# A change to a kernel

A Trainium2 kernel in Tile. Each change is traced through the code before it is run; then its result is given, and at the end why.

## The inputs

From the reference program:

~~~python
kernel_name = 'mk_adaln_ffn_d1_seqx_r4_6cd185'
~~~

The reference program's inputs, by name, type and shape:

~~~text
x: float32 [64, 64, 1024]
itok_B_0_15: int32 [64]
L0_cond_weights: float32 [16, 64, 64]
L0_ffn_qweight: int32 [1024, 768]
L0_ffn_weight_scale: float32 [1024, 1]
L0_ffn_weight_zero_point: float32 [1024, 1]
L0_ffn_bias: float32 [1024]
~~~

## The kernel

This version passes the check below.

~~~python
from contextlib import ExitStack
import concourse.bass as bass
import concourse.tile as tile
from concourse import mybir
from concourse.bass import ds, ts
from concourse._compat import with_exitstack
F32 = mybir.dt.float32
F16 = mybir.dt.float16
BF = mybir.dt.bfloat16
I32 = mybir.dt.int32
U16 = mybir.dt.uint16
AF = mybir.ActivationFunctionType
ALU = mybir.AluOpType
AX = mybir.AxisListType
QUNIT = 2.0**-24
SUMS = 2.0**-13
LARGEST = 4.0
LEAST = 2.0**-100
EXPONENT = 0x7F800000
@with_exitstack
def adaln_ffn(ctx: ExitStack, tc: tile.TileContext, x, cond, cw, qw, ws, wz, bias, out):
    nc = tc.nc
    B, C, T = x.shape
    _, NK, D = cw.shape
    N = qw.shape[2]
    P = 128
    NP = B // 2
    NG = NP // 2
    KT = T // P
    LO, HI = slice(0, C), slice(C, P)
    WARM = 49
    xf = x.rearrange("(i j) c t -> (j c) i t", j=2)
    of = out.rearrange("(i j) c t -> (j c) i t", j=2)
    const = ctx.enter_context(tc.tile_pool(name="const", bufs=1))
    xp = ctx.enter_context(tc.tile_pool(name="xp", bufs=8))
    ap = ctx.enter_context(tc.tile_pool(name="ap", bufs=2))
    hp = ctx.enter_context(tc.tile_pool(name="hp", bufs=2))
    sp = ctx.enter_context(tc.tile_pool(name="sp", bufs=4))
    unpacking = ExitStack()
    qp = unpacking.enter_context(tc.tile_pool(name="qp", bufs=3))
    ps_s = ctx.enter_context(tc.tile_pool(name="ps_s", bufs=2, space=bass.MemoryType.PSUM))
    ps_o = [ctx.enter_context(tc.tile_pool(name="ps_a", bufs=1, space=bass.MemoryType.PSUM))]
    ctx.enter_context(tc.manual_schedule())
    ctx.enter_context(nc.allow_low_precision("bounds of magnitudes alone"))
    xts = {}
    def load_pair(p, ts_=slice(0, T)):
        g, i = divmod(p, 2)
        if g not in xts:
            xts[g] = xp.tile([P, 2, T], F32, name="xt")
        nc.sync.dma_start(xts[g][:, i, ts_], xf[:, p, ts_])
    def load_x(g):
        xts[g] = xp.tile([P, 2, T], F32, name="xt")
        nc.sync.dma_start(xts[g], xf[:, 2 * g : 2 * g + 2, :])
    qr = qp.tile([P, 4, N], U16, name="qr", bufs=1)
    qv = qw.rearrange("h (w p) n -> p h w n", p=P)
    def load_q(w, n=1):
        nc.sync.dma_start(qr[:, w : w + n, :], qv[:, w // 2, w % 2 : w % 2 + n, :])
    w32 = const.tile([P, NK, D], F32, name="w32")
    cb = const.tile([NK, B], I32, name="cb")
    zsb = const.tile([P, N], F32, name="zsb")
    zsc = const.tile([P, N], F32, name="zsc")
    scb = const.tile([P, N], F32, name="scb")
    bib = const.tile([P, N], F32, name="bib")
    nc.scalar.dma_start(cb, cond.partition_broadcast(NK))
    nc.sync.dma_start(w32, cw)
    load_pair(0, slice(0, T // 2))
    load_pair(0, slice(T // 2, T))
    load_pair(1)
    load_q(0)
    load_q(1)
    load_q(2, 2)
    load_pair(2)
    load_pair(3)
    nc.sync.dma_start(scb, ws.rearrange("n o -> (n o)").partition_broadcast(P))
    nc.sync.dma_start(zsb, wz.rearrange("n o -> (n o)").partition_broadcast(P))
    load_x(2)
    dummy = const.tile([P, P], BF, name="dummy")
    nc.vector.memset(dummy, 1.0)
    one = const.tile([P, 2], F32, name="one")
    nc.vector.memset(one, 0.0)
    nc.scalar.activation(one, one, AF.Copy, bias=1.0)
    wbd = const.tile([P, 2, P], F32, name="wbd")
    nc.gpsimd.memset(wbd, 0.0)
    ones = const.tile([P, P], BF, name="ones")
    nc.gpsimd.memset(ones, 0.0)
    for h in (LO, HI):
        nc.gpsimd.memset(ones[h, h], SUMS)
    all_ones = const.tile([P, P], BF, name="all_ones")
    nc.gpsimd.memset(all_ones, SUMS)
    half = const.tile([P, 2], F32, name="half")
    nc.gpsimd.memset(half, 0.0)
    for j, h in enumerate((LO, HI)):
        nc.gpsimd.memset(half[h, j : j + 1], 1.0)
    spread = const.tile([NK, P], BF, name="spread")
    nc.gpsimd.memset(spread, LARGEST)
    kio_i = const.tile([NK, 1], I32, name="kio_i")
    nc.gpsimd.iota(kio_i, pattern=[[0, 1]], base=0, channel_multiplier=1)
    kio = const.tile([NK, 1], F32, name="kio")
    nc.vector.tensor_copy(kio, kio_i)
    off = const.tile([P, P], I32, name="off")
    nc.gpsimd.iota(off, pattern=[[1, P]], base=0, channel_multiplier=-1)
    eye = const.tile([P, P], BF, name="eye")
    nc.vector.tensor_scalar(eye, off, 0, None, ALU.is_equal)
    def powers(sums, up, down, least=True):
        if least:
            nc.vector.tensor_scalar(sums, sums, LEAST, None, ALU.max)
        nc.vector.tensor_scalar(
            down.bitcast(I32), sums.bitcast(I32), EXPONENT, EXPONENT, ALU.bitwise_and, ALU.bitwise_xor
        )
        nc.vector.tensor_scalar(up.bitcast(I32), sums.bitcast(I32), EXPONENT, None, ALU.bitwise_and)
    q16 = const.tile([P, KT, N], U16, name="q16")
    qT = q16.bitcast(F16)
    def unpack(kt, n=1):
        w = kt if kt < 2 else kt - 2 if kt < 6 else kt - 4
        to, of_ = q16[:, kt : kt + n, :], qr[:, w : w + n, :]
        if kt in (2, 3, 6, 7):
            nc.vector.tensor_scalar(to, of_, 6 if kt < 4 else 8, 63, ALU.logical_shift_right, ALU.bitwise_and)
        else:
            nc.vector.tensor_scalar(to, of_, 63, None, ALU.bitwise_and)
    tab = const.tile([P, NK, 2, D], F16, name="tab")
    wup = const.tile([P, NK], F32, name="wup")
    wupb = const.tile([P, NP], F32, name="wupb")
    wdn = const.tile([P, NK], F32, name="wdn")
    wsc = qp.tile([P, NK, D], F32, name="wsc", bufs=1)
    wmx = const.tile([P, NK], BF, name="wmx")
    tmp = {}
    def weights_largest():
        nc.vector.tensor_reduce(wmx, w32, AX.X, ALU.max, apply_absolute_value=True)
    def weights_turn():
        pt = ps_s.tile([NK, P], F32, name="pt", tag="s")
        nc.tensor.matmul(pt, lhsT=wmx, rhs=eye, start=True, stop=True)
        tmp["pt"] = pt
    def weights_diagonal():
        most = const.tile([NK, 1], F32, name="most")
        nc.vector.tensor_reduce(most, tmp["pt"], AX.X, ALU.max)
        diag = const.tile([NK, NK], BF, name="diag")
        nc.vector.tensor_scalar(diag, eye[0:NK, 0:NK], most[:, 0:1], None, ALU.mult)
        tmp["diag"] = diag
    def weights_bounds():
        pw = ps_s.tile([P, NK], F32, name="pw", tag="s")
        nc.tensor.matmul(pw, lhsT=spread, rhs=tmp["diag"], start=True, stop=True)
        tmp["pw"] = pw
    def weights_powers():
        powers(tmp["pw"], wup, wdn)
    def weights_scaled():
        nc.vector.tensor_tensor(wsc, w32, wdn.unsqueeze(2).to_broadcast([P, NK, D]), ALU.mult)
    def weights_high():
        nc.scalar.copy(tab[:, :, 0, :], wsc)
    def weights_low():
        nc.vector.tensor_tensor(tab[:, :, 1, :], wsc, tab[:, :, 0, :], ALU.subtract)
    def weights_hot():
        hot = const.tile([NK, B], BF, name="hot")
        nc.vector.tensor_scalar(hot, cb, kio[:, 0:1], None, ALU.is_equal)
        up_k = const.tile([NK, NK], F32, name="up_k")
        nc.vector.tensor_tensor(up_k, wup[0:NK, :], eye[0:NK, 0:NK], ALU.mult)
        up_1 = const.tile([NK, 1], F32, name="up_1")
        nc.vector.tensor_reduce(up_1, up_k, AX.X, ALU.add)
        up_w = const.tile([NK, P], BF, name="up_w")
        nc.vector.tensor_scalar(up_w, spread, up_1[:, 0:1], None, ALU.mult)
        tmp["hot"] = up_w, hot
    def weights_of_batches():
        up_w, hot = tmp["hot"]
        pb_ = ps_s.tile([P, B], F32, name="pb_", tag="s")
        nc.tensor.matmul(pb_, lhsT=up_w, rhs=hot, start=True, stop=True)
        for j, h in enumerate((LO, HI)):
            nc.vector.tensor_scalar(
                wupb[h], pb_.rearrange("p (i j) -> p i j", j=2)[h, :, j], 1.0 / LARGEST, None, ALU.mult
            )
    wsts = {}
    conditions = {}
    def conditions_of(p, eng=nc.sync):
        conditions[p] = [
            eng.value_load(cb[0:1, 2 * p + j : 2 * p + j + 1], min_val=0, max_val=NK - 1) for j in range(2)
        ]
    def select_pair(p, eng=nc.sync):
        g, i = divmod(p, 2)
        if i == 0:
            wsts[g] = sp.tile([P, 2, 2, 2, D], F16, name="wst")
        if p not in conditions:
            conditions_of(p, eng)
        for j, k in enumerate(conditions[p]):
            to, of_ = wsts[g][:, i, :, j, :], tab[:, ds(k, 1), :, :].rearrange("p o a d -> p (o a) d")
            if eng is nc.sync:
                eng.dma_start(to, of_)
            else:
                eng.tensor_copy(to, of_)
    def select(g):
        for p in (2 * g, 2 * g + 1):
            select_pair(p)
    st = {}
    BOTH = slice(0, 2)
    def magnitudes(g, i):
        if g not in st:
            st[g] = {
                "l1": sp.tile([P, 2], BF, name="l1"),
                "u": sp.tile([P, 2], F32, name="u"),
                "hs": sp.tile([P, 2], F32, name="hs"),
                "xs": sp.tile([P, 2], F32, name="xs"),
                "up": sp.tile([P, 2], F32, name="up"),
                "down": sp.tile([P, 2], F32, name="down"),
                "hf": ap.tile([P, 2, T], F16, name="hf"),
                "lf": ap.tile([P, 2, T], F16, name="lf"),
                "xa": ap.tile([P, 2, 2, T], F16, name="xa"),
            }
        junk = ap.tile([P, T], BF, name="junk", bufs=1)
        nc.scalar.activation(junk, xts[g][:, i, :], AF.Abs, accum_out=st[g]["l1"][:, i : i + 1])
    def bounds(g, sl=BOTH):
        pl = ps_s.tile([P, 2], F32, name="pl", tag="s")
        nc.tensor.matmul(pl[:, sl], lhsT=ones, rhs=st[g]["l1"][:, sl], start=True, stop=True)
        st[g]["pl"] = pl
    def scales(g, sl=BOTH):
        powers(st[g]["pl"][:, sl], st[g]["up"][:, sl], st[g]["down"][:, sl])
    def unscales(g):
        nc.vector.scalar_tensor_tensor(st[g]["u"], st[g]["up"], 0.25 / QUNIT, wupb[:, 2 * g : 2 * g + 2], ALU.mult, ALU.mult)
    def scales_in_full(g):
        pl = st[g]["pl"]
        powers(pl, pl, st[g]["down"])
        nc.vector.scalar_tensor_tensor(st[g]["u"], pl, 0.25 / QUNIT, wupb[:, 2 * g : 2 * g + 2], ALU.mult, ALU.mult)
    ALL = slice(0, T)
    HALVES = [slice(0, T // 2), slice(T // 2, T)]
    def split_1(g, i, ts_=ALL, sums=None):
        nc.scalar.activation(
            st[g]["hf"][:, i, ts_],
            xts[g][:, i, ts_],
            AF.Copy,
            scale=st[g]["down"][:, i : i + 1],
            accum_out=st[g]["xs"][:, i : i + 1] if sums is None else sums,
        )
    def split_2(g, i, ts_=ALL):
        nc.vector.scalar_tensor_tensor(
            st[g]["lf"][:, i, ts_],
            xts[g][:, i, ts_],
            st[g]["down"][:, i : i + 1],
            st[g]["hf"][:, i, ts_],
            ALU.mult,
            ALU.subtract,
        )
    def stack_high(g, sl=BOTH, ts_=ALL):
        hf, xa = st[g]["hf"], st[g]["xa"]
        nc.sync.dma_start(xa[LO, sl, 0, ts_], hf[LO, sl, ts_])
        nc.sync.dma_start(xa[HI, sl, 1, ts_], hf[HI, sl, ts_])
    def stack_low(g, sl=BOTH, ts_=ALL):
        lf, xa = st[g]["lf"], st[g]["xa"]
        nc.sync.dma_start(xa[HI, sl, 0, ts_], lf[LO, sl, ts_])
        nc.sync.dma_start(xa[LO, sl, 1, ts_], lf[HI, sl, ts_])
    def sums_high(g):
        st[g]["xh"] = sp.tile([P, 2, 2], F16, name="xh")
        for j, h in enumerate((LO, HI)):
            nc.scalar.copy(st[g]["xh"][h, :, j], st[g]["xs"][h, :])
    def sums_low(g, eng):
        xs, xh = st[g]["xs"], st[g]["xh"]
        for j, (h, o) in enumerate(((LO, HI), (HI, LO))):
            if eng is not nc.scalar:
                eng.tensor_tensor(xh[o, :, j], xs[h, :], xh[h, :, j], ALU.subtract)
                continue
            for i in range(2):
                s = slice(i, i + 1)
                nc.scalar.activation(xh[o, s, j], xh[h, s, j], AF.Identity, bias=xs[h, s], scale=-1.0)
    def feature_sums(g):
        xh = st[g]["xh"]
        pu = ps_s.tile([P, 2, 2], F32, name="pu", tag="s")
        for i in range(2):
            for a in range(2):
                nc.tensor.matmul(
                    pu[:, i, :],
                    lhsT=wsts[g][:, i, a].rearrange("p j d -> p (j d)"),
                    rhs=xh[:, i, :],
                    start=(a == 0),
                    stop=(a == 1),
                )
        st[g]["pu"] = pu
    def unscale_sums(g):
        for j, h in enumerate((LO, HI)):
            nc.vector.scalar_tensor_tensor(
                st[g]["hs"][h, :], st[g]["pu"][h, :, j], QUNIT, st[g]["u"][h, :], ALU.mult, ALU.mult
            )
    xm = {}
    wm = const.tile([P, 2, 2], F32, name="wm")
    pb = const.tile([P, 2, 2, 2], BF, name="pb")
    st[0] = {n: const.tile([P, 2], F32, name=n + "0") for n in ("xs", "u", "hs")}
    updown = const.tile([P, 2, 2, 2], F32, name="updown")
    def early_select(p):
        for j, h in enumerate((LO, HI)):
            k = nc.gpsimd.value_load(cb[0:1, 2 * p + j : 2 * p + j + 1], min_val=0, max_val=NK - 1)
            nc.gpsimd.tensor_copy(wbd[h, p, h], w32[h, ds(k, 1), :].rearrange("p o d -> p (o d)"))
    def early_weights(p):
        wl = const.tile([P, 1], F32, name=f"wl{p}")
        nc.vector.tensor_reduce(wl, wbd[:, p, :], AX.X, ALU.max, apply_absolute_value=True)
        nc.vector.tensor_scalar(wm[:, p, :], half, wl[:, 0:1], None, ALU.mult)
    def early_sums(p):
        junk = ap.tile([P, T], BF, name="junk", bufs=1)
        nc.scalar.activation(junk, xts[0][:, p, :], AF.Copy, accum_out=st[0]["xs"][:, p : p + 1])
    def early_magnitudes(p, n, ts_, eng):
        xm[p, n] = const.tile([P, 1], F32, name=f"xm{p}{n}")
        if eng is nc.scalar:
            junk = ap.tile([P, T], BF, name="junk", bufs=1)
            nc.scalar.activation(junk[:, ts_], xts[0][:, p, ts_], AF.Abs, accum_out=xm[p, n])
        else:
            nc.vector.tensor_reduce(xm[p, n], xts[0][:, p, ts_], AX.X, ALU.max, apply_absolute_value=True)
    def early_rows(p, n):
        nc.vector.tensor_scalar(pb[:, p, n, :], wm[:, p, :], xm[p, n][:, 0:1], LEAST, ALU.mult, ALU.max)
    def early_bounds(p, parts):
        pl = ps_s.tile([P, 2], F32, name="pl", tag="s")
        for n in range(parts):
            nc.tensor.matmul(pl, lhsT=all_ones, rhs=pb[:, p, n, :], start=(n == 0), stop=(n == parts - 1))
        tmp["pl"] = pl
    def early_scales(p):
        powers(tmp["pl"], updown[:, p, 0, :], updown[:, p, 1, :], least=False)
    def early_unscales(p):
        for j, h in enumerate((LO, HI)):
            nc.vector.tensor_scalar(st[0]["u"][h, p : p + 1], updown[h, p, 0, j : j + 1], 0.5 / QUNIT, None, ALU.mult)
    def early_stage1(p, ph, kts=range(KT)):
        for kt in kts:
            nc.tensor.matmul(
                ph[:, kt % ph.shape[1], :, :], lhsT=xts[0][:, p, ts(kt, P)], rhs=wbd[:, p, :], start=True, stop=True
            )
    def early_high(p, ph, kts):
        if p not in hs_pair:
            hs_pair[p] = [hp.tile([P, KT, P], F16, name="hh"), hp.tile([P, KT, P], F16, name="hl")]
        for j, h in enumerate((LO, HI)):
            nc.scalar.activation(
                hs_pair[p][0][:, kts, h], ph[:, :, j, :], AF.Copy, scale=updown[:, p, 1, j : j + 1]
            )
    def early_low(p, ph, kts):
        hh, hl = hs_pair[p]
        for j, h in enumerate((LO, HI)):
            nc.vector.scalar_tensor_tensor(
                hl[:, kts, h], ph[:, :, j, :], updown[:, p, 1, j : j + 1], hh[:, kts, h], ALU.mult, ALU.subtract
            )
    def early_feature_sums(p):
        s = slice(p, p + 1)
        pu = ps_s.tile([P, 1], F32, name="pu", tag="s")
        nc.tensor.matmul(pu, lhsT=wbd[:, p, :], rhs=st[0]["xs"][:, s], start=True, stop=True)
        nc.vector.tensor_copy(st[0]["hs"][:, s], pu)
    def early_zero_points(p):
        g, i = divmod(p, 2)
        zt = ap.tile([P, N], F32, name="zt", bufs=3)
        nc.scalar.activation(zt, zsb, AF.Copy, scale=st[g]["hs"][:, i : i + 1])
        tmp["zt", p] = zt
    def early_out(p):
        g, i = divmod(p, 2)
        nc.vector.scalar_tensor_tensor(
            pos[p], pos[p], st[g]["u"][:, i : i + 1], tmp["zt", p], ALU.mult, ALU.subtract
        )
        tmp["res", p] = late.tile([P, N], F32, name=f"res{p}")
        nc.vector.tensor_tensor(tmp["res", p], pos[p], scb, ALU.mult)
    def early_add(p):
        g, i = divmod(p, 2)
        xt = xts[g][:, i, :]
        nc.gpsimd.tensor_tensor(xt, xt, tmp["res", p], ALU.add)
    hs_pair = {}
    def stage1(p):
        g, i = divmod(p, 2)
        ph = ps_o[2].tile([P, KT, 2, D], F32, name="ph")
        for kt in range(KT):
            for j in range(2):
                for a in range(2):
                    nc.tensor.matmul(
                        ph[:, kt, j, :],
                        lhsT=st[g]["xa"][:, i, j, ts(kt, P)],
                        rhs=wsts[g][:, i, a, j, :],
                        start=(a == 0),
                        stop=(a == 1),
                    )
        return ph.rearrange("p k j d -> p k (j d)")
    def stage1_high(p, ph, kts=slice(0, KT)):
        if p not in hs_pair:
            hs_pair[p] = [hp.tile([P, KT, P], F16, name="hh"), hp.tile([P, KT, P], F16, name="hl")]
        nc.scalar.copy(hs_pair[p][0][:, kts, :], ph[:, kts, :])
    def stage1_low(p, ph, kts=slice(0, KT)):
        hh, hl = hs_pair[p]
        nc.vector.tensor_tensor(hl[:, kts, :], ph[:, kts, :], hh[:, kts, :], ALU.subtract)
    pos = {}
    def products(po, p, kts, ks, cols, at):
        for kt in kts:
            for k in ks:
                for c, a in zip(cols, at):
                    nc.tensor.matmul(
                        po[:, a],
                        lhsT=hs_pair[p][k][:, kt, :],
                        rhs=qT[:, kt, c],
                        start=(kt == 0 and k == 0),
                        stop=(kt == KT - 1 and k == 1),
                    )
    BANKS = [slice(0, 512), slice(512, N)]
    def stage2_tiles(p, kts, ks=range(2)):
        if p not in pos:
            pos[p] = ps_o[p % 2].tile([P, N], F32, name="po", tag="po")
        products(pos[p], p, kts, ks, BANKS, BANKS)
    def stage2_bank(p, n, ks=range(2), kts=range(KT)):
        if p not in pos:
            pos[p] = ps_o[p % 2].tile([P, N], F32, name="po", tag="po")
        for k in ks:
            products(pos[p], p, kts, [k], [BANKS[n]], [BANKS[n]])
    def stage2(p):
        for n in range(2):
            stage2_bank(p, n)
    def add_bias(p):
        g, i = divmod(p, 2)
        xt = xts[g][:, i, :]
        nc.gpsimd.tensor_tensor(xt, xt, bib, ALU.add)
    def zero_points(p):
        g, i = divmod(p, 2)
        zt = ap.tile([P, N], F32, name="zt", bufs=3)
        nc.scalar.activation(zt, zsc, AF.Copy, scale=st[g]["hs"][:, i : i + 1])
        xt = xts[g][:, i, :]
        nc.gpsimd.tensor_tensor(xt, xt, zt, ALU.subtract)
    def scale_out(p, cols=slice(0, N), po=None):
        g, i = divmod(p, 2)
        po = pos[p][:, cols] if po is None else po
        nc.vector.scalar_tensor_tensor(po, po, st[g]["u"][:, i : i + 1], scb[:, cols], ALU.mult, ALU.mult)
    def accumulate(p, cols=slice(0, N), po=None):
        g, i = divmod(p, 2)
        po = pos[p][:, cols] if po is None else po
        nc.vector.tensor_tensor(xts[g][:, i, cols], po, xts[g][:, i, cols], ALU.add)
    def store(p, cols=slice(0, N)):
        g, i = divmod(p, 2)
        nc.sync.dma_start(of[:, p, cols], xts[g][:, i, cols])
    pc = ps_s.tile([P, P], F32, name="pc", tag="s")
    FIRST, SECOND = slice(0, 1), slice(1, 2)
    LOWER, UPPER = slice(0, KT // 2), slice(KT // 2, KT)
    for _ in range(WARM):
        nc.tensor.matmul(pc, lhsT=dummy, rhs=dummy, start=True, stop=True)
    early = ExitStack()
    ps_e = early.enter_context(tc.tile_pool(name="ps_e", bufs=2, space=bass.MemoryType.PSUM))
    ph0a, ph0b = [ps_e.tile([P, KT // 2, 2, D], F32, name="ph0") for _ in range(2)]
    ph1 = ps_e.tile([P, KT, 2, D], F32, name="ph1", bufs=1)
    HALF = [slice(0, T // 2), slice(T // 2, T)]
    early_select(0)
    early_select(1)
    for n in range(2, 6):
        conditions_of(n, nc.gpsimd)
    weights_largest()
    early_weights(0)
    early_magnitudes(0, 0, HALF[0], nc.scalar)
    early_stage1(0, ph0a, range(0, 4))
    early_magnitudes(0, 1, HALF[1], nc.vector)
    early_rows(0, 0)
    early_rows(0, 1)
    early_stage1(0, ph0b, range(4, 6))
    early_bounds(0, 2)
    early_stage1(0, ph0b, range(6, KT))
    early_scales(0)
    early_high(0, ph0a, LOWER)
    early_high(0, ph0b, UPPER)
    early_weights(1)
    unpack(0)
    early_stage1(1, ph1)
    weights_turn()
    unpack(1)
    early_low(0, ph0a, LOWER)
    stage2_tiles(0, range(0, 2), [0])
    weights_diagonal()
    early_magnitudes(1, 0, ALL, nc.scalar)
    weights_bounds()
    stage2_tiles(0, range(0, 2), [1])
    early_sums(0)
    unpack(2, 2)
    early_low(0, ph0b, UPPER)
    weights_powers()
    early_rows(1, 0)
    stage2_tiles(0, range(2, 3))
    early_bounds(1, 1)
    early_scales(1)
    stage2_tiles(0, range(3, 4))
    magnitudes(1, 0)
    early_high(1, ph1, slice(0, KT))
    unpack(4, 2)
    weights_scaled()
    stage2_tiles(0, range(4, 5))
    bounds(1, FIRST)
    unpack(6, 2)
    scales(1, FIRST)
    weights_high()
    stage2_tiles(0, range(5, KT))
    early_low(1, ph1, slice(0, KT))
    early.close()
    for n in ("b", "h"):
        ps_o.append(ctx.enter_context(tc.tile_pool(name="ps_" + n, bufs=1, space=bass.MemoryType.PSUM)))
    split_1(1, 0)
    stack_high(1, FIRST)
    split_2(1, 0)
    stack_low(1, FIRST)
    weights_low()
    unpacking.close()
    late = ctx.enter_context(tc.tile_pool(name="late", bufs=1))
    for n in range(2, 6):
        select_pair(n, nc.gpsimd)
    magnitudes(1, 1)
    stage2_tiles(1, range(0, 4), [0])
    early_feature_sums(0)
    bounds(1, SECOND)
    early_sums(1)
    early_unscales(0)
    scales(1, SECOND)
    split_1(1, 1)
    stack_high(1, SECOND)
    early_zero_points(0)
    stage2_tiles(1, range(0, 4), [1])
    split_2(1, 1)
    stack_low(1, SECOND)
    early_out(0)
    magnitudes(2, 0)
    load_x(3)
    nc.sync.dma_start(bib, bias.partition_broadcast(P))
    early_unscales(1)
    weights_hot()
    stage2_tiles(1, range(4, 7))
    ph = stage1(2)
    stage1_high(2, ph)
    magnitudes(2, 1)
    sums_high(1)
    sums_low(1, nc.gpsimd)
    stage2_tiles(1, range(7, KT))
    early_feature_sums(1)
    stage1_low(2, ph)
    stage2_bank(2, 0, [0], range(0, 6))
    bounds(2)
    scales(2)
    split_1(2, 0)
    stage2_bank(2, 0, [0], range(6, KT))
    weights_of_batches()
    stage2_bank(2, 0, [1])
    early_zero_points(1)
    split_1(2, 1)
    unscales(1)
    unscales(2)
    split_2(2, 0)
    stack_high(2, FIRST)
    stack_low(2, FIRST)
    feature_sums(1)
    unscale_sums(1)
    ph = stage1(3)
    stage1_high(3, ph)
    early_out(1)
    magnitudes(3, 0)
    sums_high(2)
    magnitudes(3, 1)
    early_zero_points(2)
    stage2_bank(2, 1)
    stage1_low(3, ph)
    sums_low(2, nc.vector)
    split_2(2, 1)
    stack_high(2, SECOND)
    stack_low(2, SECOND)
    nc.vector.tensor_tensor(zsc, zsb, scb, ALU.mult)
    load_x(4)
    early_zero_points(3)
    select(3)
    add_bias(4)
    add_bias(5)
    LATE = {5 + 2 * n: ((add_bias, early_add)[n % 2], n // 2) for n in range(8)}
    def window(p):
        g, i = divmod(p, 2)
        if p + 1 < NP:
            ph = stage1(p + 1)
        if i == 1 and g + 2 < NG:
            bounds(g + 2)
        if i == 1 and g + 1 < NG:
            feature_sums(g + 1)
        if p - 1 < 4:
            early_out(p - 1)
        else:
            scale_out(p - 1)
        if i == 1 and g + 2 < NG:
            scales_in_full(g + 2)
        if i == 1 and g + 1 < NG:
            unscale_sums(g + 1)
        if p + 1 < NP:
            stage1_high(p + 1, ph)
        if p - 1 >= 4:
            accumulate(p - 1)
            store(p - 1)
        if p + 1 < NP:
            stage1_low(p + 1, ph)
        if i == 0:
            if g + 3 < NG:
                load_x(g + 3)
            if g + 1 < NG:
                sums_high(g + 1)
                sums_low(g + 1, nc.scalar)
            if g + 2 < NG:
                magnitudes(g + 2, 0)
                magnitudes(g + 2, 1)
            if g + 1 < NG:
                add_bias(p + 2)
                add_bias(p + 3)
            if g + 2 < NG:
                select(g + 2)
        else:
            if g + 2 < NG:
                for n in range(2):
                    split_1(g + 2, n)
                    split_2(g + 2, n)
                stack_high(g + 2)
                stack_low(g + 2)
            if g + 1 < NG:
                zero_points(p + 1)
                zero_points(p + 2)
        if p in LATE:
            what, n = LATE[p]
            what(n)
            if what is early_add:
                store(n)
        if p < NP - 1:
            stage2(p)
    for p in range(3, NP):
        window(p)
    p = NP - 1
    for cols, pool, tag in ((slice(0, 512), ps_o[1], "po"), (slice(512, 768), ps_o[2], "ph"), (slice(768, N), ps_o[0], "po")):
        po = pool.tile([P, cols.stop - cols.start], F32, name="pe", tag=tag)
        products(po, p, range(KT), range(2), [cols], [slice(0, cols.stop - cols.start)])
        scale_out(p, cols, po)
        accumulate(p, cols, po)
        store(p, cols)
_FIELDS = 4
def _by_field(a):
    return a.reshape(*a.shape[:-1], -1, _FIELDS).swapaxes(-1, -2).reshape(a.shape)
def _by_feature(a):
    return a.reshape(*a.shape[:-1], _FIELDS, -1).swapaxes(-1, -2).reshape(a.shape)
def _twice(a):
    return a[None].repeat(2, 0).transpose(0, 2, 1, 3).reshape(-1, len(a), a.shape[2])
def _words(a):
    b = a.astype("<i4", copy=False).reshape(len(a), -1, 3).view("u1").reshape(len(a), -1, 12)
    b = b[..., [0, 1, 4, 8, 5, 9, 2, 3, 6, 7, 10, 11]]
    return _by_field(b.copy().view("<u2").transpose(2, 1, 0))
_LAYOUTS = {
    "x": _by_field,
    "itok_B_0_15": lambda a: a,
    "L0_cond_weights": _twice,
    "L0_ffn_qweight": _words,
    "L0_ffn_weight_scale": lambda a: _by_field(a[:, 0])[:, None],
    "L0_ffn_weight_zero_point": lambda a: _by_field(a[:, 0])[:, None],
    "L0_ffn_bias": _by_field,
}
_OUTS = [((64, 64, 1024), "float32")]
def kernel(**inputs):
    import numpy as _np
    import concourse.bacc as _bacc
    import concourse.tile as _tile
    from concourse import mybir as _mybir
    from concourse.bass_utils import run_bass_kernel_spmd as _run
    nc = _bacc.Bacc("TRN2", target_bir_lowering=False, num_devices=1)
    arrays, args = {}, []
    for name, layout in _LAYOUTS.items():
        a = _np.ascontiguousarray(layout(_np.ascontiguousarray(inputs[name])))
        arrays[f"in_{name}_dram"] = a
        args.append(nc.dram_tensor(f"in_{name}_dram", a.shape, _mybir.dt.from_np(a.dtype), kind="ExternalInput").ap())
    for i, (shape, dtype) in enumerate(_OUTS):
        dt = _mybir.dt.from_np(_np.dtype(dtype))
        args.append(nc.dram_tensor(f"out_{i}_dram", shape, dt, kind="ExternalOutput").ap())
    with _tile.TileContext(nc) as tc:
        adaln_ffn(tc, *args)
    r = _run(nc, [arrays], core_ids=[0])
    got = tuple(_np.ascontiguousarray(_by_feature(_np.asarray(r.results[0][f"out_{i}_dram"]))) for i in range(len(_OUTS)))
    return got[0]
~~~

## The check

Each version is built for the chip and then run in the instruction-level simulator with its race detector on. The run must end, and the outputs must be finite and agree with the reference within bounds. A version can fail by a data race, a semaphore race, a deadlock, NaN or inf, wrong values, a read of memory that it has not written, or a refusal by the build. The simulator fills memory that was never written with NaN and refuses most reads of bytes that still belong to an earlier tile. Tile gives a tile its slot at its first write; tiles of one tag take their slots in the order in which the code first writes them, while other ready work may be reordered; a deadlock over slots is found when the kernel is built.

## Change 1, to the kernel above

~~~diff
--- before.py
+++ after.py
@@ -28,7 +28,7 @@
     NG = NP // 2
     KT = T // P
     LO, HI = slice(0, C), slice(C, P)
-    WARM = 49
+    WARM = 42
     xf = x.rearrange("(i j) c t -> (j c) i t", j=2)
     of = out.rearrange("(i j) c t -> (j c) i t", j=2)
     const = ctx.enter_context(tc.tile_pool(name="const", bufs=1))
@@ -43,11 +43,11 @@
     ctx.enter_context(tc.manual_schedule())
     ctx.enter_context(nc.allow_low_precision("bounds of magnitudes alone"))
     xts = {}
-    def load_pair(p, ts_=slice(0, T)):
+    def load_pair(p, ts_=slice(0, T), queue=nc.sync):
         g, i = divmod(p, 2)
         if g not in xts:
             xts[g] = xp.tile([P, 2, T], F32, name="xt")
-        nc.sync.dma_start(xts[g][:, i, ts_], xf[:, p, ts_])
+        queue.dma_start(xts[g][:, i, ts_], xf[:, p, ts_])
     def load_x(g):
         xts[g] = xp.tile([P, 2, T], F32, name="xt")
         nc.sync.dma_start(xts[g], xf[:, 2 * g : 2 * g + 2, :])
@@ -63,7 +63,7 @@
     bib = const.tile([P, N], F32, name="bib")
     nc.scalar.dma_start(cb, cond.partition_broadcast(NK))
     nc.sync.dma_start(w32, cw)
-    load_pair(0, slice(0, T // 2))
+    load_pair(0, slice(0, T // 2), nc.scalar)
     load_pair(0, slice(T // 2, T))
     load_pair(1)
     load_q(0)
@@ -279,10 +279,14 @@
     pb = const.tile([P, 2, 2, 2], BF, name="pb")
     st[0] = {n: const.tile([P, 2], F32, name=n + "0") for n in ("xs", "u", "hs")}
     updown = const.tile([P, 2, 2, 2], F32, name="updown")
-    def early_select(p):
-        for j, h in enumerate((LO, HI)):
-            k = nc.gpsimd.value_load(cb[0:1, 2 * p + j : 2 * p + j + 1], min_val=0, max_val=NK - 1)
-            nc.gpsimd.tensor_copy(wbd[h, p, h], w32[h, ds(k, 1), :].rearrange("p o d -> p (o d)"))
+    def early_select(p, j, eng):
+        h = (LO, HI)[j]
+        k = eng.value_load(cb[0:1, 2 * p + j : 2 * p + j + 1], min_val=0, max_val=NK - 1)
+        to, of_ = wbd[h, p, h], w32[h, ds(k, 1), :].rearrange("p o d -> p (o d)")
+        if eng is nc.scalar:
+            eng.copy(to, of_)
+        else:
+            eng.tensor_copy(to, of_)
     def early_weights(p):
         wl = const.tile([P, 1], F32, name=f"wl{p}")
         nc.vector.tensor_reduce(wl, wbd[:, p, :], AX.X, ALU.max, apply_absolute_value=True)
@@ -426,30 +430,31 @@
     ph0a, ph0b = [ps_e.tile([P, KT // 2, 2, D], F32, name="ph0") for _ in range(2)]
     ph1 = ps_e.tile([P, KT, 2, D], F32, name="ph1", bufs=1)
     HALF = [slice(0, T // 2), slice(T // 2, T)]
-    early_select(0)
-    early_select(1)
-    for n in range(2, 6):
+    early_select(0, 0, nc.gpsimd)
+    early_select(0, 1, nc.scalar)
+    early_select(1, 0, nc.gpsimd)
+    early_select(1, 1, nc.gpsimd)
+    for n in range(2, 8):
         conditions_of(n, nc.gpsimd)
-    weights_largest()
     early_weights(0)
     early_magnitudes(0, 0, HALF[0], nc.scalar)
     early_stage1(0, ph0a, range(0, 4))
     early_magnitudes(0, 1, HALF[1], nc.vector)
     early_rows(0, 0)
     early_rows(0, 1)
-    early_stage1(0, ph0b, range(4, 6))
+    early_stage1(0, ph0b, range(4, KT))
     early_bounds(0, 2)
-    early_stage1(0, ph0b, range(6, KT))
     early_scales(0)
     early_high(0, ph0a, LOWER)
     early_high(0, ph0b, UPPER)
     early_weights(1)
     unpack(0)
     early_stage1(1, ph1)
+    weights_largest()
+    early_low(0, ph0a, LOWER)
+    stage2_tiles(0, range(0, 2), [0])
     weights_turn()
     unpack(1)
-    early_low(0, ph0a, LOWER)
-    stage2_tiles(0, range(0, 2), [0])
     weights_diagonal()
     early_magnitudes(1, 0, ALL, nc.scalar)
     weights_bounds()
@@ -484,9 +489,8 @@
     weights_low()
     unpacking.close()
     late = ctx.enter_context(tc.tile_pool(name="late", bufs=1))
-    for n in range(2, 6):
+    for n in range(2, 8):
         select_pair(n, nc.gpsimd)
-    magnitudes(1, 1)
     stage2_tiles(1, range(0, 4), [0])
     early_feature_sums(0)
     bounds(1, SECOND)
@@ -546,7 +550,6 @@
     nc.vector.tensor_tensor(zsc, zsb, scb, ALU.mult)
     load_x(4)
     early_zero_points(3)
-    select(3)
     add_bias(4)
     add_bias(5)
     LATE = {5 + 2 * n: ((add_bias, early_add)[n % 2], n // 2) for n in range(8)}
~~~

### Trace

1. Hunks in order.
 - `WARM` 49→42: fewer warm-up matmuls into `pc`, tag "s".
 - `load_pair` gains `queue`; the first half of pair 0 goes on `nc.scalar`, into `xts[0][:, 0, 0:512]`.
 - `early_select(p, j, eng)`: writes `wbd[h, p, h]` from `w32`, one of the four on the scalar engine.
 - Prologue: four explicit selects; `conditions_of` for pairs 2..7 on gpsimd; `weights_largest` moved down; `early_stage1(0, ph0b, ...)` merged before `early_bounds`; `early_low(0, ph0a, LOWER)` and `stage2_tiles(0, range(0, 2), [0])` moved above `weights_turn()` and `unpack(1)`.
 - `select_pair` on gpsimd for pairs 2..7 (`wsts` groups 1..3, tag "wst"); `magnitudes(1, 1)` removed.
 - `select(3)` removed.

2. `WARM`. The loop runs for indices 0 to 41, each a matmul with start and stop True into `pc`. Nothing reads `pc`. The count carries no data, so only timing moves.

3. `load_pair` on the scalar queue. `xts[0]` is created by this call, and the two halves cover columns 0:512 and 512:1024 of `i=0`. The regions are disjoint. Could the first reader, `early_magnitudes(0, 0, HALF[0], nc.scalar)`, run before the load lands? Tile places a wait on the DMA's semaphore by tracked access, and the Trainium skill's DMA page lets SP and ACT both issue plain HWDGE copies. The issuing engine is legal, and the read-after-write is tracked.

4. `early_select`. Calls are (0,0) gpsimd, (0,1) scalar, (1,0) gpsimd, (1,1) gpsimd. All four (p, j) pairs are covered, as in the old loops. For (0,1), `to` is `wbd[64:128, 0, 64:128]` and `of_` is `w32[64:128, k, :]`, both [64, 64] F32 in SBUF. `eng.copy(to, of_)` on ScalarE is legal there. `cb` is loaded by DMA before this, and the zero fill of `wbd` on gpsimd is traced earlier, so the write after it is ordered across engines. This closes on `nc.gpsimd.memset(wbd, 0.0)` preceding the selects in the code.

5. `conditions_of` for 2..7. That holds 12 values on gpsimd instead of 8. Is there register room? The Trainium skill does not say how many registers the engine offers; the printed lines do not settle it. The keys 6 and 7 are then read by `select_pair(6/7, nc.gpsimd)`, so the engine matches the values.

6. Merged `early_stage1(0, ph0b, range(4, KT))`. With `ph0b.shape[1]` = 4, kt 4,5,6,7 map to 0..3, the same matmuls as before. `early_bounds(0, 2)` then writes `pl`, a different bank. `pb[:, 0, 0]` and `pb[:, 0, 1]` are written by `early_rows(0, 0)` and `(0, 1)` ahead of it. No change in data.

7. `weights_largest` moved. Its output `wmx` is read by `weights_turn()`, which follows it. `w32` is not altered in between. Tag "s" sequence: `pc`, `pl`, `pt`, each with its last access traced before the slot is needed again. This order holds.

8. The moved `stage2_tiles`. New order after `unpack(0)`: `early_stage1(1, ph1)`, `weights_largest()`, `early_low(0, ph0a, LOWER)`, `stage2_tiles(0, range(0, 2), [0])`, `weights_turn()`, `unpack(1)`. What does the matmul read? `products` loops kt in 0,1 with k=0 and columns 0:512 and 512:1024:
 - kt=0: `lhsT=hs_pair[0][0][:, 0, :]`, rhs `qT[:, 0, c]`. `hh` comes from `early_high(0, ph0a, LOWER)`; `qT[:, 0]` is the fp16 view of `q16[:, 0]`, written by `unpack(0)`.
 - kt=1: `hs_pair[0][0][:, 1, :]` is written. rhs is `qT[:, 1, c]`, that is `q16[:, 1, :]`, bytes 2048 to 4095 of each partition's row.

9. Who writes `q16[:, 1, :]` before this read? `unpack(kt, n)` writes `q16[:, kt : kt + n, :]`. The calls are `unpack(0)`, `unpack(1)`, `unpack(2, 2)`, `unpack(4, 2)`, `unpack(6, 2)`. Only `unpack(1)` covers index 1, and it now comes after the matmul in the code. Could Tile reorder to rescue it? Dependencies follow program order: the read at kt=1 has no earlier writer of those bytes, and the later `unpack(1)` becomes a write after that read, so it is held behind the matmul. In the old order `unpack(1)` stood before the stage 2 call. `q16` is a `const` tile with one slot, and no earlier pass filled those bytes. The matmul reads memory that was never written.

10. The second prologue suspicion is the removed `magnitudes(1, 1)`. Does any line take its place? The remaining calls for g=1 are `magnitudes(1, 0)` alone, and `window` starts at p=3, asking only for g+2. The l1 writer is `accum_out=st[g]["l1"][:, i : i + 1]`, so only column 0 of group 1 is written. Then `bounds(1, SECOND)` uses `rhs=st[1]["l1"][:, 1:2]`. That column has no writer: a second unwritten read, later than the first. `scales(1, SECOND)` and `split_1(1, 1)` would take their scale from it.

11. `select(3)` removed, with `select_pair(6)` and `(7)` now early. `wsts` groups 1, 2, 3 take three of the four slots of `sp`, all written from `tab` after `weights_low()`. `select(4)`, at p=4, takes the fourth, and `select(5)`, at p=6, reuses group 1's slot, whose last reader is `stage1(3)`, traced before. Group 3 is complete before `stage1(6)`. No slot cycle appears.

12. Weighing. Both finds are reads without a writer in program order, certain on every schedule. The one at kt=1 of `stage2_tiles(0, range(0, 2), [0])` is met first; the `l1` column follows. NaN in `pos[0]` would be the consequence of the first, but the fault is the read of unwritten `q16` bytes. Nothing certain was found that the build would refuse earlier; the register count is the only open point. The forecast is an uninitialised read.

Verdict before the run: it reads memory that it has not written, or goes out of bounds (chance of passing: 2 in 100).

### Result

The version read memory that it had not written, or went out of bounds.

~~~text
RuntimeError: Attempt to read data for sbuf tensor q16_131 (id: 27) accessed memory that's uninitialized
~~~

## Trying a fix

Step 9 found this fault: `q16_131` is the `q16` that `stage2_tiles(0, range(0, 2), [0])` reads at kt=1 before `unpack(1)`. Step 10's read, column 1 of group 1's `l1`, is the same slip. Each needs its writer ahead of its reader.

~~~diff
--- before.py
+++ after.py
@@ -452,8 +452,8 @@
     early_stage1(1, ph1)
     weights_largest()
+    unpack(1)
     early_low(0, ph0a, LOWER)
     stage2_tiles(0, range(0, 2), [0])
     weights_turn()
-    unpack(1)
     weights_diagonal()
     early_magnitudes(1, 0, ALL, nc.scalar)
@@ -492,4 +492,5 @@
     for n in range(2, 8):
         select_pair(n, nc.gpsimd)
+    magnitudes(1, 1)
     stage2_tiles(1, range(0, 4), [0])
     early_feature_sums(0)
~~~

`unpack(1)` needs only `qr`, loaded earlier, so `q16[:, 1, :]` is filled before the matmul and no wait cycle arises. `magnitudes(1, 1)` fills `l1` before `bounds(1, SECOND)` in its former place, and adds no tile. The run reached the simulator, so the build accepted the twelve held values and the slots. What remains is a fault later in the run, in the scalar-engine selection or the earlier `wst` writes; both look sound. Chance of passing: 90 in 100.

The patched version passed the check.

The pass confirms both writers in place together; neither hunk was tested alone, and nothing ran on a chip. The patch cures the fault. It gives up having `early_low(0, ph0a, LOWER)` ahead of `unpack(1)` on VectorE; the line between that call and `stage2_tiles(0, range(0, 2), [0])` would also serve. The forecast's "adds no tile" is false: `magnitudes(1, 1)` makes one more `junk`, in its one slot. The forecast also placed the scalar-engine selection later in the run, but `early_select(0, 1, nc.scalar)` comes before the read that failed: that matmul's `hh` operand is computed from `wbd`.

## Why change 1 failed

The check refuses most reads of SBUF bytes not yet written, this matmul's among them, and Tile makes a read wait only for writers that stand before it in the code. The passing kernel was protected because `unpack(1)` stood above the stage 2 call. The same rule holds for the `accum_out` column that `bounds(1, SECOND)` reads.

A chip would be harmed: the first high product of pair 0 at kt 1 would multiply by leftover SBUF bytes, and nothing recomputes it, since the later `[1]` call adds only the `hl` product.

The trace in hindsight. The forecast was right. Steps 8 and 9 decided it, and both hold. Recounted: 1024 columns of 2 bytes put the slice at bytes 2048 to 4095, and six pairs give the 12 values of step 5. The result settles that step's register doubt for the build, because the version reached a simulated read.

The second fault, in step 10, is also real in the code. The message shows only the first fault, so this one was never run alone.

To carry over. When a change hoists a consumer that loops over slices of a tile filled piece by piece, list each slice it reads and find its writer above the new position. When it drops a producer call, look for another writer of that column before the readers that stayed.
